# A change to a kernel

A Trainium2 kernel in raw Bass. Each change is traced through the code before it is run; then its result is given, and at the end why.

## The kernel

This version passes the check below. Parts that the changes do not touch are left out, as marked.

~~~python
from contextlib import ExitStack
import concourse.bass as bass
from concourse import mybir
F32 = mybir.dt.float32
I32 = mybir.dt.int32
ALU = mybir.AluOpType
ACT = mybir.ActivationFunctionType
AX = mybir.AxisListType
P = 128
EPS = 1e-5
class Step:
    def __init__(self, count, n, base=0, unroll=1, turn=None):
        self.count, self.n, self.base, self.unroll, self.turn = count, n, base, unroll, turn
    def number(self, k=0):
        return self.n + k if self.turn is None else self.turn * self.unroll + (self.base + self.n + k)
    def least(self, k=0):
        return self.base + self.n + k
    def there(self, k=0):
        return self.turn is not None or 0 <= self.n + k < self.count
    def of(self, size, k=0):
        use, place = divmod(self.n + k, size)
        if self.turn is None:
            return use, place
        return self.turn * (self.unroll // size) + (self.base // size + use), place
    def do(self, stage, k=0, ring=2):
        if self.there(k):
            stage(*self.of(2, k), *(self.of(ring, k) if ring != 2 else ()))
def run(eng, count, loops, behind, body):
    done = 0
    for begin, end, unroll in loops:
        assert begin % unroll == 0 and end % unroll == 0
        for n in range(done, begin):
            body(Step(count, n))
        with eng.Fori(0, (end - begin) // unroll) as turn:
            turn = eng.snap(turn)
            for n in range(unroll):
                body(Step(count, n, begin, unroll, turn))
        done = end
    for n in range(done, count + behind):
        body(Step(count, n))
def gnn_layer(nc, x, src, dst, edge_attr, W1_f, b1_f, W2_f, b2_f, W1_r, b1_r, W2_r, b2_r, Wn1, bn1, Wn2, bn2, out):
    N, D = x.shape
    E = src.shape[0]
    M = W2_f.shape[1]
    assert D == 64 and M == P
    SRC, DST = 0, 1
    JT = 2
    KB = 2 * JT
    NT = -(-E // (P * JT)) * JT
    NB = NT // JT
    PAIRS = NB // 2
    TB = NT // 2
    TAIL = E - (NT - 1) * P
    RING = 4
    assert NB % 2 == 0 and 0 < TAIL < P and TB < P
    SPARE = N
    PAD = SPARE + KB * P
    ROWS = -(-(PAD + 2 * P) // P) * P
    ZC = (ROWS - N) * M // P
    G = 8
    WIN = G * P
    NW = -(-N // WIN)
    NRING = 4
    LASTP = (N - (NW - 1) * WIN) // G
    KEPT = NW // NRING
    MORE = 10
    MORE_FROM = KEPT - MORE
    assert NW % 2 == 0 and N % G == 0 and G * D == 2 * KB * D and 2 * KEPT <= PAIRS and 4 * KEPT <= NB
    table = nc.dram_tensor("table", (ROWS, M), F32, kind="Internal").ap()
    numbers = nc.dram_tensor("numbers", (2, NT * P), I32, kind="Internal").ap()
    behind_nodes = table[N:ROWS, :].rearrange("r m -> (r m)").rearrange("(p c) -> p c", p=P)
    with ExitStack() as ctx:
        def sb(name, shape, dt=F32):
            return ctx.enter_context(nc.sbuf_tensor(name, shape, dt))
        def sem(name):
            return ctx.enter_context(nc.semaphore(name))
        def sems(name):
            return [sem(f"{name}{s}") for s in range(2)]
        bank = [ctx.enter_context(nc.psum_tensor(f"bank{b}", [P, 512], F32)) for b in range(8)]
        ident = sb("ident", [P, P])
# ... lines 81 to 91 left out
        wn2 = sb("wn2", [P, D])
        b1 = sb("b1", [P, 2])
        b2 = sb("b2", [P, 2])
        b2_wide = sb("b2_wide", [P, 2, P])
        b2n = sb("b2n", [P, KB, M])
        bn1_col = sb("bn1_col", [P, 1])
        bn2_rows = sb("bn2_rows", [P, G, D])
        ends_int = sb("ends_int", [TB, 2, 2, P], I32)
        ends_row = sb("ends_row", [TB, 2, 2, P])
        ends_col = sb("ends_col", [P, NT, 2])
        def two(name, shape, dt=F32):
            return [sb(f"{name}{s}", [P] + shape, dt) for s in range(2)]
        edge_in = two("edge_in", [JT, D])
# ... lines 105 to 108 left out
        got_even = sb("got_even", [P, PAIRS, KB * D])
# ... lines 110 to 123 left out
        before = two("before", [KB])
# ... lines 125 to 128 left out
        nx = [sb(f"nx{p}", [P, G, D]) for p in range(NRING)]
        ntab = [same[p // 2][:, :, :].rearrange("p a b -> p (a b)")[:, p % 2 * G * M:(p % 2 + 1) * G * M]
                for p in range(NRING)]
        all_sums = sb("all_sums", [P, NW, G])
        all_rstd = sb("all_rstd", [P, NW, G])
        ncentred = two("ncentred", [G, D])
        nsquares = two("nsquares", [G, D])
        nvar = two("nvar", [G])
        nstd = two("nstd", [G])
        nh = [sb(f"nh{p}", [P, G, D]) for p in range(NRING)]
        nxb = two("nxb", [G, D])
        nxh = [sb(f"nxh{p}", [P, G, D]) for p in range(NRING)]
        kept_more = sb("kept_more", [P, MORE, G * D])
        nturned = two("nturned", [G // 2 * P])
        nhidden = two("nhidden", [G * P])
        nout = two("nout", [G, D])
        s_params = sem("params_in")
# ... lines 146 to 164 left out
        s_centred = sems("centred_ready")
# ... lines 166 to 171 left out
        s_turned = sems("turned_ready")
# ... lines 173 to 189 left out
        b_centred = sems("b_centred_ready")
# ... lines 191 to 193 left out
        b_rstd = sems("b_rstd_ready")
# ... lines 195 to 197 left out
        b_product = sems("b_product_done")
        b_rows = sems("b_rows_ready")
        b_stored = sems("b_rows_stored")
        s_kept = sem("kept_windows_in")
        n_x = [sem(f"n_x_in{p}") for p in range(NRING - 1)]
        n_tab = [sem(f"n_table_in{p}") for p in range(NRING)]
        n_centred = sems("n_centred_ready")
        n_h = sems("n_h_ready")
        n_xb = sems("n_x_plus_bias")
        n_xh = sems("n_x_plus_h")
        n_turned = sems("n_table_transposed")
        n_hidden = sems("n_hidden_ready")
        n_l2 = sems("n_layer2_done")
        n_out = sems("n_out_ready")
        n_stored = sems("n_stored")
        N_PARAMS = 15
        block = ctx.enter_context(nc.Block())
        def first(i):
            return isinstance(i, int) and i == 0
        def in_ring(w, k):
            place = w.of(NRING, k)[1]
            return not (place == NRING - 1 or place == 1 and MORE_FROM <= w.least(k) // NRING < KEPT)
        def wait_for_x(eng, w, k):
            turn, place = w.of(NRING, k)
            if in_ring(w, k):
                missing = MORE if place == 1 and w.least(k) // NRING >= KEPT else 0
                eng.wait_ge(n_x[place], 16 * (turn + 1 - missing))
            elif first(turn):
                eng.wait_ge(s_kept, 16 * (KEPT + MORE))
        def window_of_x(w, k):
            turn, place = w.of(NRING, k)
            if in_ring(w, k):
                return nx[place][:, :, :]
            if place == 1:
                return kept_more[:, bass.ds(turn - MORE_FROM, 1), :].rearrange("p a (g d) -> p (a g) d", d=D)
            return got_even[:, bass.ds(2 * turn, 2), :].rearrange("p a (g d) -> p (a g) d", d=D)
        @block.sync
        def _(sp):
            def param(to, of):
                sp.dma_start(to, of).then_inc(s_params, 16)
            def set_up():
                for k in range(NRING):
                    Step(NW, 0).do(load_x_begin, k, ring=NRING)
                for half in range(2):
                    sp.dma_start(wn1_h[half * D:(half + 1) * D, half, :], Wn1[M:M + D, :]).then_inc(s_wn1h, 16)
                sp.wait_ge(s_padded, 2)
                full = TB * P
                rest = (TB - 1) * P
                for end, a in ((SRC, src), (DST, dst)):
                    sp.dma_start(ends_int[:, end, 0, :], a[0:full].rearrange("(t p) -> t p", p=P)).then_inc(s_ends, 16)
                    sp.dma_start(ends_int[0:TB - 1, end, 1, :],
                                 a[full:full + rest].rearrange("(t p) -> t p", p=P)).then_inc(s_ends, 16)
                    sp.dma_start(ends_int[TB - 1:TB, end, 1, 0:TAIL],
                                 a[full + rest:E].rearrange("(t p) -> t p", t=1)).then_inc(s_ends, 16)
                param(w2[:, 0, :], W2_r)
                param(w2[:, 1, :], W2_f)
                param(wn1_agg[:, :], Wn1[0:M, :])
                param(b2[:, 0:1], b2_r.rearrange("(p a) -> p a", a=1))
                param(b2[:, 1:2], b2_f.rearrange("(p a) -> p a", a=1))
                param(w1_ends[:, 1, :], W1_f[0:2 * D, :])
                param(w1_ends[0:D, 0, :], W1_r[D:2 * D, :])
                param(w1_ends[D:2 * D, 0, :], W1_r[0:D, :])
                param(w1_edge[:, 0, :], W1_r[2 * D:3 * D, :])
                param(w1_edge[:, 1, :], W1_f[2 * D:3 * D, :])
                param(b1[:, 0:1], b1_r.rearrange("(p a) -> p a", a=1))
                param(b1[:, 1:2], b1_f.rearrange("(p a) -> p a", a=1))
                param(wn2[:, :], Wn2)
                param(bn1_col[:, :], bn1.rearrange("(p a) -> p a", a=1))
                for k in range(NRING, 6):
                    Step(NW, 0).do(load_x_begin, k, ring=NRING)
                param(bn2_rows[:, :, :], bn2.rearrange("(a b d) -> a b d", a=1, b=1).to_broadcast([P, G, D]))
                sp.wait_ge(s_ends, 6 * 16)
                for end in (SRC, DST):
                    sp.dma_start(numbers[end, :].rearrange("(b t p) -> t b p", b=2, p=P),
                                 ends_int[:, end, :, :]).then_inc(s_numbers, 16)
# ... lines 273 to 290 left out
            def node_rows(a, i, s):
                return a[bass.ds((2 * i + s) * WIN, WIN), :].rearrange("(p g) d -> p (g d)", g=G)
            def is_last(i, s):
                return isinstance(i, int) and 2 * i + s == NW - 1
            def last_rows(a):
                return a[(NW - 1) * WIN:N, :].rearrange("(p g) d -> p (g d)", g=G)
            def load_window(a, i, s, to, landed):
                if is_last(i, s):
                    sp.dma_start(to[0:LASTP, :], last_rows(a)).then_inc(landed, 16)
                else:
                    sp.dma_start(to, node_rows(a, i, s)).then_inc(landed, 16)
            def store_window(a, i, s, of, stored):
                if is_last(i, s):
                    sp.dma_start(last_rows(a), of[0:LASTP, :]).then_inc(stored, 16)
                else:
                    sp.dma_start(node_rows(a, i, s), of).then_inc(stored, 16)
            def flat(a):
                return a[:, :, :].rearrange("p g d -> p (g d)")
            def load_x_begin(i, s, turn, place):
                if not first(turn):
                    sp.wait_ge(b_centred[s], i - 1)
                load_window(x, i, s, flat(nx[place]), b_x[place])
            def store_rows(i, s):
                sp.wait_ge(b_rows[s], 2 * (i + 1))
                store_window(table[0:N, :], i, s, nhidden[s][:, :], b_stored[s])
            def begin(w):
                w.do(load_x_begin, 6, ring=NRING)
                w.do(store_rows, -1)
                if w.least() == 3:
                    sp.wait_ge(s_numbers, 32)
                    load(0, 0)
                    load(0, 1)
                    sp.wait_ge(s_zeros, 1)
                    sp.dma_start(behind_nodes, zeros[:, :]).then_inc(s_table0, 16)
            set_up()
            run(sp, NW, [(4, 88, 4)], 1, begin)
            def keep_window(v):
                sp.wait_ge(s_centred[0], 2 * v + 2)
                sp.dma_start(got_even[:, bass.ds(2 * v, 2), :].rearrange("p a c -> p (a c)"),
                             x[bass.ds((v * NRING + NRING - 1) * WIN, WIN), :].rearrange("(p g) d -> p (g d)", g=G)
                             ).then_inc(s_kept, 16)
            def batch(w):
                if w.least() >= 2:
                    w.do(load)
                v, rest = w.of(4)
                if rest == 3:
                    keep_window(v)
            for v in range(MORE):
                first_node = ((MORE_FROM + v) * NRING + 1) * WIN
                sp.dma_start(kept_more[:, v, :], x[first_node:first_node + WIN, :]
                             .rearrange("(p g) d -> p (g d)", g=G)).then_inc(s_kept, 16)
            run(sp, NB, [(4, 96, 4)], 0, batch)
            def load_x(w, k):
                if not w.there(k) or not in_ring(w, k):
                    return
                i, s = w.of(2, k)
                turn, place = w.of(NRING, k)
                if not first(turn):
                    sp.wait_ge(n_centred[s], i - 1)
                    sp.wait_ge(n_xb[s], i - 1)
                else:
                    for q in range(2):
                        sp.wait_ge(b_centred[q], NW // 2)
                load_window(x, i, s, flat(nx[place]), n_x[place])
            def load_table(i, s, turn, place):
                if not first(turn):
                    sp.wait_ge(n_turned[s], 2 * (i - 1))
                load_window(table[0:N, :], i, s, ntab[place], n_tab[place])
            def store(i, s):
                sp.wait_ge(n_out[s], i + 1)
                store_window(out, i, s, flat(nout[s]), n_stored[s])
            for k in range(NRING):
                load_x(Step(NW, 0), k)
            for s in range(2):
                sp.wait_ge(s_added[s], 16 * KB * PAIRS)
            for k in range(3):
                Step(NW, 0).do(load_table, k, ring=NRING)
            for k in range(NRING, 6):
                load_x(Step(NW, 0), k)
            def window(w):
                load_x(w, 6)
                w.do(load_table, 3, ring=NRING)
                w.do(store, -1)
            split = (MORE_FROM - 2) * NRING
            run(sp, NW, [(4, split, NRING), (split, 88, NRING)], 1, window)
            for s in range(2):
                sp.wait_ge(n_stored[s], 16 * (NW // 2))
        @block.gpsimd
        def _(pool):
# ... lines 380 to 382 left out
            pool.iota(spare[:, :], pattern=[[P, KB]], base=SPARE, channel_multiplier=1,
                      allow_small_or_imprecise_dtypes=True).then_inc(s_const, 1)
            pool.memset(ident[:, :], 0.0).then_inc(s_filled, 1)
            pool.memset(earlier[:, :], 1.0).then_inc(s_filled, 1)
            pool.wait_ge(s_filled, 2)
            pool.affine_select(out=ident[:, :], in_=ident[:, :], compare_op=ALU.not_equal, fill=1.0, base=0,
                               pattern=[[-1, P]], channel_multiplier=1).then_inc(s_const, 1)
# ... lines 390 to 392 left out
            def gather(to, numbers, landed, tiles=range(KB)):
                for k in tiles:
                    pool.indirect_dma_start(to[:, k * D:(k + 1) * D], None, x,
                                            bass.IndirectOffsetOnAxis(ap=numbers[:, k:k + 1], axis=0)
                                            ).then_inc(landed, 16)
# ... lines 398 to 412 left out
            def gather_odd(w):
                pair = w.of(2, 2 * RING)[0]
                turn, place = w.of(2 * RING, 2 * RING)
                place //= 2
                half = w.n % 2
                if half == 0:
                    pool.wait_ge(s_gat[place], turn)
                    pool.wait_ge(s_centred[1], pair - RING + 1)
                    pool.sem_inc(s_gathers_begun, 1)
                gather(got_odd[place][:, 0, :], gather_at[place], s_got[place],
                       range(half * JT, (half + 1) * JT))
            pool.wait_ge(s_first, 1)
            for i in range(PAIRS):
                if i < RING:
                    gather(got_odd[i][:, 0, :], gather_first[:, (2 * i + 1) * KB:(2 * i + 2) * KB], s_got[i])
                gather(got_even[:, i, :], gather_first[:, 2 * i * KB:(2 * i + 1) * KB], s_got_even)
            def batch(w):
                w.do(scatter)
                if w.there(2 * RING):
                    gather_odd(w)
            run(pool, NB, [(8, 88, 2 * RING)], 0, batch)
            def sum_x(w):
                i, s = w.of(2)
                turn, place = w.of(NRING)
                wait_for_x(pool, w, 0)
                if first(i) and s == 0:
                    pool.wait_ge(s_params, 16 * N_PARAMS)
                pool.tensor_tensor(nxb[s][:, :, :], window_of_x(w, 0), bn2_rows[:, :, :], ALU.add).then_inc(n_xb[s], 1)
                pool.wait_ge(n_xb[s], i + 1)
                pool.wait_ge(n_h[s], i + 1)
                if not first(turn):
                    pool.wait_ge(n_out[s], i - 1)
                pool.tensor_tensor(nxh[place][:, :, :], nxb[s][:, :, :], nh[place][:, :, :], ALU.add
                                   ).then_inc(n_xh[s], 1)
            split = MORE_FROM * NRING
            run(pool, NW, [(4, split, NRING), (split, 96, NRING)], 0, sum_x)
        @block.scalar
        def _(act):
            def square(i, s):
                act.wait_ge(s_centred[s], i + 1)
                if not first(i):
                    act.wait_ge(s_var[s], i)
                act.activation(squares[s][:, :, :], centred[s][:, :, :], ACT.Square,
                               scale=D ** -0.5).then_inc(s_squared[s], 1)
            def root(i, s):
                act.wait_ge(s_var[s], i + 1)
                act.activation(std[s][:, :], var[s][:, :], ACT.Sqrt, bias=eps[:, 0:1]).then_inc(s_std[s], 1)
            def copy_turned(i, s):
                act.wait_ge(s_turn[s], i + 1)
                if not first(i):
                    act.wait_ge(s_l1[s], i)
                act.copy(turned[s][:, :], bank[s][:, 0:JT * P]).then_inc(s_turned[s], 1)
                act.copy(turned_edge[s][:, :], bank[s][0:D, JT * P:2 * JT * P]).then_inc(s_turned[s], 1)
            def relu(i, s):
                act.wait_ge(s_l1[s], i + 1)
                if not first(i):
                    act.wait_ge(s_l2[s], i)
                for end in (SRC, DST):
                    act.activation(hidden[s][:, end, :], bank[2 + s][:, end * JT * P:(end + 1) * JT * P], ACT.Relu,
                                   bias=b1[:, end:end + 1]).then_inc(s_hidden[s], 1)
            def copy_sums(i, s):
                act.wait_ge(s_joined[s], i + 1)
                if not first(i):
                    act.wait_ge(s_added[s], 16 * KB * i)
                act.copy(to_send[s][:, :, :].rearrange("p k m -> p (k m)"), bank[6 + s][:, :]).then_inc(s_send[s], 1)
            def batch(w):
                w.do(root)
                w.do(relu, -1)
                w.do(square, 1)
                w.do(copy_sums, -2)
                w.do(copy_turned)
            def square_begin(i, s):
                act.wait_ge(b_centred[s], i + 1)
                if not first(i):
                    act.wait_ge(b_var[s], i)
                act.activation(nsquares[s][:, :, :], ncentred[s][:, :, :], ACT.Square,
                               scale=D ** -0.5).then_inc(b_squared[s], 1)
            def root_begin(i, s):
                act.wait_ge(b_var[s], i + 1)
                act.activation(nstd[s][:, :], nvar[s][:, :], ACT.Sqrt, bias=eps[:, 0:1]).then_inc(b_std[s], 1)
            def copy_begin(i, s):
                act.wait_ge(b_turn[s], i + 1)
                if not first(i):
                    act.wait_ge(b_product[s], i)
                act.copy(nturned[s][:, :], bank[s][:, :]).then_inc(b_turned[s], 1)
            def copy_rows(half):
                def copy(i, s):
                    act.wait_ge(b_product[s], i + 1)
                    if not first(i):
                        act.wait_ge(b_stored[s], 16 * i)
                    act.copy(nhidden[s][:, half * 512:(half + 1) * 512], bank[2 + 2 * s + half][:, :]
                             ).then_inc(b_rows[s], 1)
                return copy
            def begin(w):
                w.do(root_begin, 2)
                w.do(square_begin, 3)
                w.do(copy_begin, 1)
                w.do(copy_rows(0), -1)
                w.do(copy_rows(1), -1)
# ... lines 512 to 517 left out
            run(act, NW, [(4, 92, 4)], 1, begin)
            act.wait_ge(s_params, 16 * N_PARAMS)
            square(0, 0)
            run(act, NB, [(4, 96, 2)], 2, batch)
            def relu_nodes(i, s):
                act.wait_ge(n_turned[s], 2 * (i + 1))
                if not first(i):
                    act.wait_ge(n_l2[s], i)
                for odd in range(2):
                    act.activation(nhidden[s][:, odd * 512:odd * 512 + 512], bank[2 + 2 * s + odd][:, :], ACT.Relu,
                                   bias=bn1_col[:, 0:1]).then_inc(n_hidden[s], 1)
            run(act, NW, [(4, 96, 4)], 0, lambda w: w.do(relu_nodes))
        @block.tensor
        def _(pe):
            pe.wait_ge(s_const, 6)
            pe.wait_ge(s_rowf, 1)
            for end in (SRC, DST):
                for b in range(2):
                    c = (2 * end + b) * TB
                    last = pe.transpose(bank[6][:, c:c + TB], ends_row[:, end, b, :], ident[0:TB, 0:TB])
            last.then_inc(s_setup_pe, 1)
            pe.wait_ge(s_wn1h, 32)
            def turn_weights():
                pe.wait_ge(s_params, 16 * N_PARAMS)
                for end in (SRC, DST):
                    last = pe.transpose(bank[7][:, end * M:(end + 1) * M], w2[:, end, :], ident[:, :])
                last.then_inc(s_setup_pe, 1)
            def weight_products():
                pe.wait_ge(s_setup_ev, 3)
                pe.wait_ge(s_b2wide, 2)
                for end in (SRC, DST):
                    pe.matmul(bank[6][:, end * M:(end + 1) * M], w2t[:, end, :], wn1_agg[:, :], start=True, stop=True)
                for end in (SRC, DST):
                    last = pe.matmul(bank[6][:, (2 + end) * M:(3 + end) * M], b2_wide[:, end, :], wn1_agg[:, :],
                                     start=True, stop=True)
                last.then_inc(s_setup_pe, 1)
            def turn_begin(i, s, turn, place):
                pe.wait_ge(b_h[s], i + 1)
                if not first(i):
                    pe.wait_ge(b_turned[s], i)
                for q in range(G // 2):
                    last = pe.transpose(bank[s][:, q * P:(q + 1) * P],
                                        nh[place][:, 2 * q:2 * q + 2, :].rearrange("p g d -> p (g d)"), ident[:, :])
                last.then_inc(b_turn[s], 1)
            def product(i, s):
                pe.wait_ge(b_turned[s], i + 1)
                if not first(i):
                    pe.wait_ge(b_rows[s], 2 * i)
                for q in range(G // 2):
                    half, c = divmod(q * 2 * M, 512)
                    last = pe.matmul(bank[2 + 2 * s + half][:, c:c + 2 * M], nturned[s][:, q * P:(q + 1) * P],
                                     wn1_h[:, :, :].rearrange("p a m -> p (a m)"), start=True, stop=True)
                last.then_inc(b_product[s], 1)
            def begin(w):
                w.do(turn_begin, 1, ring=NRING)
                w.do(product)
                if w.least() == 1:
                    turn_weights()
                if w.least() == 3:
                    weight_products()
# ... lines 578 to 618 left out
            def join(i, s):
                pe.wait_ge(s_message[s], i + 1)
                pe.wait_ge(s_same[s], i + 1)
                if not first(i):
                    pe.wait_ge(s_send[s], i)
                for k in range(KB):
                    for o in range(k, KB):
                        last = pe.matmul(bank[6 + s][:, k * M:(k + 1) * M], same[s][:, o, k * P:(k + 1) * P],
                                         message[s][:, o, :], start=(o == k), stop=(o == KB - 1))
                last.then_inc(s_joined[s], 1)
            def batch(w):
                w.do(join, -2)
                w.do(turn)
                w.do(layer2, -1)
                w.do(layer1)
            run(pe, NB, [(4, 96, 2)], 2, batch)
            for s in range(2):
                pe.wait_ge(s_send[s], PAIRS)
                pe.wait_ge(s_message[s], PAIRS)
            def turn_table(i, s, turn, place):
                pe.wait_ge(n_tab[place], 16 * (turn + 1))
                if not first(i):
                    pe.wait_ge(n_hidden[s], 2 * i)
                for odd in range(2):
                    for q in range(G // 2):
                        g = 2 * q + odd
                        last = pe.transpose(bank[2 + 2 * s + odd][:, q * P:(q + 1) * P],
                                            ntab[place][:, g * M:(g + 1) * M], ident[:, :])
                    last.then_inc(n_turned[s], 1)
            def layer2_nodes(i, s):
                if not first(i):
                    pe.wait_ge(n_out[s], i)
                pe.wait_ge(n_hidden[s], 2 * (i + 1))
                for odd in range(2):
                    for q in range(G // 2):
                        g, c = 2 * q + odd, (odd * (G // 2) + q) * P
                        last = pe.matmul(bank[6 + s][:, g * D:(g + 1) * D], nhidden[s][:, c:c + P], wn2[:, :],
                                         start=True, stop=True)
                last.then_inc(n_l2[s], 1)
            def window(w):
                w.do(turn_table, ring=NRING)
                w.do(layer2_nodes, -1)
            run(pe, NW, [(4, 96, 4)], 1, window)
        @block.vector
        def _(dve):
            dve.memset(eps[:, :], EPS).then_inc(s_const, 1)
# ... lines 665 to 677 left out
            def copy_turned_weights():
                dve.wait_ge(s_params, 16 * N_PARAMS)
                for end in (SRC, DST):
                    dve.tensor_copy(b2_wide[:, end, :], b2[:, end:end + 1].to_broadcast([P, P])).then_inc(s_b2wide, 1)
                dve.wait_ge(s_setup_pe, 2)
                dve.tensor_copy(w2t[:, :, :].rearrange("p a m -> p (a m)"), bank[7][:, 0:2 * M]).then_inc(s_setup_ev, 1)
            def copy_weight_products():
                dve.wait_ge(s_setup_pe, 3)
                dve.tensor_copy(w2n[:, :, :].rearrange("p a m -> p (a m)"), bank[6][:, 0:2 * M]).then_inc(s_setup_ev, 1)
                for j in range(JT):
                    dve.tensor_copy(b2n[:, 2 * j:2 * j + 2, :].rearrange("p a m -> p (a m)"),
                                    bank[6][:, 2 * M:4 * M]).then_inc(s_setup_ev, 1)
            ends = ends_col[:, :, :].rearrange("p t e -> p (t e)")
            def gather_rows(w):
                place = w.of(2 * RING, 2 * RING)[1] // 2
                dve.tensor_copy(gather_at[place][:, :], gather_first[:, bass.ds(w.number(2 * RING + 1) * KB, KB)]
                                ).then_inc(s_gat[place], 1)
            def centre(w, k):
                i, s = w.of(2, k)
                if s == 0:
                    rows = got_even[:, bass.ds(i, 1), :]
                else:
                    turn, place = w.of(2 * RING, k)
                    rows = got_odd[place // 2][:, :, :]
                    dve.wait_ge(s_got[place // 2], 16 * KB * (turn + 1))
                rows = rows.rearrange("p a (k d) -> p (a k) d", d=D)
                if not first(i):
                    dve.wait_ge(s_h[s], i)
                dve.tensor_reduce(sums[s][:, :], rows, AX.X, ALU.add).then_inc(s_sums[s], 1)
                dve.wait_ge(s_sums[s], i + 1)
                dve.scalar_tensor_tensor(out=centred[s][:, :, :], in0=sums[s][:, :].to_broadcast([P, KB, D]),
                                         scalar=-1.0 / D, in1=rows, op0=ALU.mult, op1=ALU.add
                                         ).then_inc(s_centred[s], 1)
# ... lines 711 to 723 left out
            def variance(i, s):
                dve.wait_ge(s_squared[s], i + 1)
                dve.tensor_reduce(var[s][:, :], squares[s][:, :, :], AX.X, ALU.add).then_inc(s_var[s], 1)
# ... lines 727 to 738 left out
            def aim(i, s):
                dve.wait_ge(s_moved[s], i + 1)
                if not first(i):
                    dve.wait_ge(s_added[s], 16 * KB * i)
                dve.tensor_tensor(scatter_at[s][:, :], moved[s][:, :], ids[s][:, :], ALU.add).then_inc(s_sat[s], 1)
            def messages(i, s):
                dve.wait_ge(s_l2[s], i + 1)
                if not first(i):
                    dve.wait_ge(s_joined[s], i)
                dve.tensor_tensor(message[s][:, :, :].rearrange("p k m -> p (k m)"), bank[4 + s][:, :],
                                  b2n[:, :, :].rearrange("p k m -> p (k m)"), ALU.add).then_inc(s_message[s], 1)
            def normal(i, s):
                dve.wait_ge(s_std[s], i + 1)
                dve.reciprocal(rstd[s][:, :], std[s][:, :]).then_inc(s_rstd[s], 1)
                dve.wait_ge(s_rstd[s], i + 1)
                if not first(i):
                    dve.wait_ge(s_turn[s], i)
                dve.scalar_tensor_tensor(out=h_ends[s][:, :, :], in0=centred[s][:, :, :], scalar=0.0,
                                         in1=rstd[s][:, :].to_broadcast([P, KB, D]), op0=ALU.max, op1=ALU.mult
                                         ).then_inc(s_h[s], 1)
            def batch(w):
                w.do(variance)
                w.do(aim, -2)
                if w.there(1):
                    centre(w, 1)
                w.do(match, -1)
                w.do(normal)
                if w.n % 2 == 0 and w.there(2 * RING):
                    gather_rows(w)
                w.do(targets, -1)
                w.do(messages, -1)
            def of_window(a, i, s):
                return a[:, bass.ds(2 * i + s, 1), :].rearrange("p a g -> p (a g)")
            def sum_begin(i, s, turn, place):
                dve.wait_ge(b_x[place], 16 * (turn + 1))
                dve.tensor_reduce(of_window(all_sums, i, s), nx[place][:, :, :], AX.X, ALU.add).then_inc(b_sums[s], 1)
            def centre_begin(i, s, turn, place):
                dve.wait_ge(b_sums[s], i + 1)
                if not first(i):
                    dve.wait_ge(b_h[s], i)
                of_all = of_window(all_sums, i, s)
                dve.scalar_tensor_tensor(out=ncentred[s][:, :, :], in0=of_all.to_broadcast([P, G, D]),
                                         scalar=-1.0 / D, in1=nx[place][:, :, :], op0=ALU.mult, op1=ALU.add
                                         ).then_inc(b_centred[s], 1)
            def variance_begin(i, s):
                dve.wait_ge(b_squared[s], i + 1)
                dve.tensor_reduce(nvar[s][:, :], nsquares[s][:, :, :], AX.X, ALU.add).then_inc(b_var[s], 1)
            def invert_begin(i, s):
                dve.wait_ge(b_std[s], i + 1)
                dve.reciprocal(of_window(all_rstd, i, s), nstd[s][:, :]).then_inc(b_rstd[s], 1)
            def normal_begin(i, s, turn, place):
                dve.wait_ge(b_rstd[s], i + 1)
                of_all = of_window(all_rstd, i, s)
                if not first(turn):
                    dve.wait_ge(b_turn[s], i - 1)
                dve.scalar_tensor_tensor(out=nh[place][:, :, :], in0=ncentred[s][:, :, :], scalar=0.0,
                                         in1=of_all.to_broadcast([P, G, D]), op0=ALU.max, op1=ALU.mult
                                         ).then_inc(b_h[s], 1)
# ... lines 797 to 816 left out
            dve.wait_ge(s_setup_ev, 6)
            dve.wait_ge(s_const, 6)
            dve.wait_ge(s_got_even, 16 * KB * PAIRS)
            centre(Step(NB, 0), 0)
            run(dve, NB, [(8, 88, 2 * RING)], 2, batch)
            def centre_nodes(w, k):
                if not w.there(k):
                    return
                i, s = w.of(2, k)
                wait_for_x(dve, w, k)
                if not first(i):
                    dve.wait_ge(n_h[s], i)
                dve.scalar_tensor_tensor(out=ncentred[s][:, :, :],
                                         in0=all_sums[:, bass.ds(2 * i + s, 1), :].rearrange("p a g -> p (a g)")
                                         .to_broadcast([P, G, D]),
                                         scalar=-1.0 / D, in1=window_of_x(w, k), op0=ALU.mult, op1=ALU.add
                                         ).then_inc(n_centred[s], 1)
            def normal_nodes(i, s, turn, place):
                dve.wait_ge(n_centred[s], i + 1)
                if not first(turn):
                    dve.wait_ge(n_xh[s], i - 1)
                dve.scalar_tensor_tensor(out=nh[place][:, :, :], in0=ncentred[s][:, :, :], scalar=0.0,
                                         in1=all_rstd[:, bass.ds(2 * i + s, 1), :].rearrange("p a g -> p (a g)")
                                         .to_broadcast([P, G, D]), op0=ALU.max, op1=ALU.mult).then_inc(n_h[s], 1)
            def output(i, s, turn, place):
                dve.wait_ge(n_l2[s], i + 1)
                dve.wait_ge(n_xh[s], i + 1)
                if not first(i):
                    dve.wait_ge(n_stored[s], 16 * i)
                dve.tensor_tensor(nout[s][:, :, :].rearrange("p g d -> p (g d)"), bank[6 + s][:, :],
                                  nxh[place][:, :, :].rearrange("p g d -> p (g d)"), ALU.add).then_inc(n_out[s], 1)
            def window(w):
                centre_nodes(w, 3)
                w.do(normal_nodes, 2, ring=NRING)
                w.do(output, -1, ring=NRING)
            for k in range(3):
                centre_nodes(Step(NW, 0), k)
                if k < 2:
                    Step(NW, 0).do(normal_nodes, k, ring=NRING)
            split = (MORE_FROM - 1) * NRING
            run(dve, NW, [(4, split, NRING), (split, 92, NRING)], 1, window)
_INS = ['x', 'src', 'dst', 'edge_attr_64', 'L0_gnn_W1_f', 'L0_gnn_b1_f', 'L0_gnn_W2_f', 'L0_gnn_b2_f',
        'L0_gnn_W1_r', 'L0_gnn_b1_r', 'L0_gnn_W2_r', 'L0_gnn_b2_r', 'L0_gnn_Wn1', 'L0_gnn_bn1', 'L0_gnn_Wn2',
        'L0_gnn_bn2']
def kernel(**inputs):
# ... lines 862 to 867 left out
    for name in _INS:
        a = _np.ascontiguousarray(inputs[name])
        arrays[f"in_{name}"] = a
        args.append(nc.dram_tensor(f"in_{name}", a.shape, _mybir.dt.from_np(a.dtype), kind="ExternalInput").ap())
    out = nc.dram_tensor("out_x", inputs["x"].shape, _mybir.dt.float32, kind="ExternalOutput").ap()
# ... lines 873 to 876 left out
~~~

## The check

Each version is built for the chip and then run in the instruction-level simulator with its race detector on. The run must end, and the outputs must be finite and agree with the reference within bounds. A version can fail by a data race, a semaphore race, a deadlock, NaN or inf, wrong values, a read of memory that it has not written, or a refusal by the build. The simulator fills memory that was never written with NaN and refuses most reads of bytes that still belong to an earlier tile.

## Change 1, to the kernel above

~~~diff
--- before.py
+++ after.py
@@ -95,7 +95,7 @@
         b2_wide = sb("b2_wide", [P, 2, P])
         b2n = sb("b2n", [P, KB, M])
         bn1_col = sb("bn1_col", [P, 1])
-        bn2_rows = sb("bn2_rows", [P, G, D])
+        bn2_col = sb("bn2_col", [P, 1])
         ends_int = sb("ends_int", [TB, 2, 2, P], I32)
         ends_row = sb("ends_row", [TB, 2, 2, P])
         ends_col = sb("ends_col", [P, NT, 2])
@@ -136,8 +136,7 @@
         nvar = two("nvar", [G])
         nstd = two("nstd", [G])
         nh = [sb(f"nh{p}", [P, G, D]) for p in range(NRING)]
-        nxb = two("nxb", [G, D])
-        nxh = [sb(f"nxh{p}", [P, G, D]) for p in range(NRING)]
+        nxh = [sb(f"nxh{p}", [P, G, D]) for p in range(NRING - 1)]
         kept_more = sb("kept_more", [P, MORE, G * D])
         nturned = two("nturned", [G // 2 * P])
         nhidden = two("nhidden", [G * P])
@@ -198,36 +197,31 @@
         b_product = sems("b_product_done")
         b_rows = sems("b_rows_ready")
         b_stored = sems("b_rows_stored")
-        s_kept = sem("kept_windows_in")
-        n_x = [sem(f"n_x_in{p}") for p in range(NRING - 1)]
+        e_means = sem("e_scaled_means_ready")
+        e_x = [sem(f"e_x_in{p}") for p in range(NRING)]
+        e_h = sems("e_h_ready")
+        e_xh = sems("e_x_plus_h")
+        e_stored = [sem(f"e_x_plus_h_stored{p}") for p in range(NRING - 1)]
+        n_x = [sem(f"n_x_plus_h_in{p}") for p in range(NRING - 1)]
         n_tab = [sem(f"n_table_in{p}") for p in range(NRING)]
-        n_centred = sems("n_centred_ready")
-        n_h = sems("n_h_ready")
-        n_xb = sems("n_x_plus_bias")
-        n_xh = sems("n_x_plus_h")
         n_turned = sems("n_table_transposed")
         n_hidden = sems("n_hidden_ready")
         n_l2 = sems("n_layer2_done")
+        n_biased = sems("n_layer2_biased")
+        n_back = sems("n_layer2_transposed")
         n_out = sems("n_out_ready")
         n_stored = sems("n_stored")
-        N_PARAMS = 15
+        N_PARAMS = 16
         block = ctx.enter_context(nc.Block())
         def first(i):
             return isinstance(i, int) and i == 0
         def in_ring(w, k):
             place = w.of(NRING, k)[1]
             return not (place == NRING - 1 or place == 1 and MORE_FROM <= w.least(k) // NRING < KEPT)
-        def wait_for_x(eng, w, k):
+        def skipped(w, k):
+            return MORE if w.of(NRING, k)[1] == 1 and w.least(k) // NRING >= KEPT else 0
+        def kept_slot(w, k):
             turn, place = w.of(NRING, k)
-            if in_ring(w, k):
-                missing = MORE if place == 1 and w.least(k) // NRING >= KEPT else 0
-                eng.wait_ge(n_x[place], 16 * (turn + 1 - missing))
-            elif first(turn):
-                eng.wait_ge(s_kept, 16 * (KEPT + MORE))
-        def window_of_x(w, k):
-            turn, place = w.of(NRING, k)
-            if in_ring(w, k):
-                return nx[place][:, :, :]
             if place == 1:
                 return kept_more[:, bass.ds(turn - MORE_FROM, 1), :].rearrange("p a (g d) -> p (a g) d", d=D)
             return got_even[:, bass.ds(2 * turn, 2), :].rearrange("p a (g d) -> p (a g) d", d=D)
@@ -265,7 +259,8 @@
                 param(bn1_col[:, :], bn1.rearrange("(p a) -> p a", a=1))
                 for k in range(NRING, 6):
                     Step(NW, 0).do(load_x_begin, k, ring=NRING)
-                param(bn2_rows[:, :, :], bn2.rearrange("(a b d) -> a b d", a=1, b=1).to_broadcast([P, G, D]))
+                for half in range(2):
+                    param(bn2_col[half * D:(half + 1) * D, :], bn2.rearrange("(p a) -> p a", a=1))
                 sp.wait_ge(s_ends, 6 * 16)
                 for end in (SRC, DST):
                     sp.dma_start(numbers[end, :].rearrange("(b t p) -> t b p", b=2, p=P),
@@ -324,34 +319,35 @@
                     sp.dma_start(behind_nodes, zeros[:, :]).then_inc(s_table0, 16)
             set_up()
             run(sp, NW, [(4, 88, 4)], 1, begin)
-            def keep_window(v):
-                sp.wait_ge(s_centred[0], 2 * v + 2)
-                sp.dma_start(got_even[:, bass.ds(2 * v, 2), :].rearrange("p a c -> p (a c)"),
-                             x[bass.ds((v * NRING + NRING - 1) * WIN, WIN), :].rearrange("(p g) d -> p (g d)", g=G)
-                             ).then_inc(s_kept, 16)
+            def load_x_edge(i, s, turn, place):
+                if not first(turn):
+                    sp.wait_ge(e_xh[s], i - 1)
+                else:
+                    sp.wait_ge(b_centred[s], NW // 2)
+                load_window(x, i, s, flat(nx[place]), e_x[place])
+            def store_xh(w, k):
+                if not w.there(k) or not in_ring(w, k):
+                    return
+                i, s = w.of(2, k)
+                sp.wait_ge(e_xh[s], i + 1)
+                place = w.of(NRING, k)[1]
+                store_window(out, i, s, flat(nxh[place]), e_stored[place])
             def batch(w):
                 if w.least() >= 2:
                     w.do(load)
-                v, rest = w.of(4)
-                if rest == 3:
-                    keep_window(v)
-            for v in range(MORE):
-                first_node = ((MORE_FROM + v) * NRING + 1) * WIN
-                sp.dma_start(kept_more[:, v, :], x[first_node:first_node + WIN, :]
-                             .rearrange("(p g) d -> p (g d)", g=G)).then_inc(s_kept, 16)
-            run(sp, NB, [(4, 96, 4)], 0, batch)
-            def load_x(w, k):
+                w.do(load_x_edge, 2, ring=NRING)
+                store_xh(w, -1)
+            for k in range(2):
+                Step(NW, 0).do(load_x_edge, k, ring=NRING)
+            run(sp, NB, [(4, MORE_FROM * NRING, 4), (MORE_FROM * NRING, 92, 4)], 1, batch)
+            def load_xh(w, k):
                 if not w.there(k) or not in_ring(w, k):
                     return
                 i, s = w.of(2, k)
                 turn, place = w.of(NRING, k)
                 if not first(turn):
-                    sp.wait_ge(n_centred[s], i - 1)
-                    sp.wait_ge(n_xb[s], i - 1)
-                else:
-                    for q in range(2):
-                        sp.wait_ge(b_centred[q], NW // 2)
-                load_window(x, i, s, flat(nx[place]), n_x[place])
+                    sp.wait_ge(n_out[s], i - 1)
+                load_window(out, i, s, flat(nx[place]), n_x[place])
             def load_table(i, s, turn, place):
                 if not first(turn):
                     sp.wait_ge(n_turned[s], 2 * (i - 1))
@@ -359,20 +355,23 @@
             def store(i, s):
                 sp.wait_ge(n_out[s], i + 1)
                 store_window(out, i, s, flat(nout[s]), n_stored[s])
+            for place, turns in ((0, KEPT + 1), (1, KEPT + 1 - MORE), (2, KEPT)):
+                sp.wait_ge(e_stored[place], 16 * turns)
+            for s in range(2):
+                sp.wait_ge(e_xh[s], NW // 2)
             for k in range(NRING):
-                load_x(Step(NW, 0), k)
+                load_xh(Step(NW, 0), k)
             for s in range(2):
                 sp.wait_ge(s_added[s], 16 * KB * PAIRS)
             for k in range(3):
                 Step(NW, 0).do(load_table, k, ring=NRING)
-            for k in range(NRING, 6):
-                load_x(Step(NW, 0), k)
             def window(w):
-                load_x(w, 6)
                 w.do(load_table, 3, ring=NRING)
-                w.do(store, -1)
-            split = (MORE_FROM - 2) * NRING
-            run(sp, NW, [(4, split, NRING), (split, 88, NRING)], 1, window)
+                w.do(store, -2)
+                if w.least() >= 2:
+                    load_xh(w, 2)
+            split = (MORE_FROM - 1) * NRING
+            run(sp, NW, [(4, split, NRING), (split, 92, NRING)], 2, window)
             for s in range(2):
                 sp.wait_ge(n_stored[s], 16 * (NW // 2))
         @block.gpsimd
@@ -431,21 +430,6 @@
                 if w.there(2 * RING):
                     gather_odd(w)
             run(pool, NB, [(8, 88, 2 * RING)], 0, batch)
-            def sum_x(w):
-                i, s = w.of(2)
-                turn, place = w.of(NRING)
-                wait_for_x(pool, w, 0)
-                if first(i) and s == 0:
-                    pool.wait_ge(s_params, 16 * N_PARAMS)
-                pool.tensor_tensor(nxb[s][:, :, :], window_of_x(w, 0), bn2_rows[:, :, :], ALU.add).then_inc(n_xb[s], 1)
-                pool.wait_ge(n_xb[s], i + 1)
-                pool.wait_ge(n_h[s], i + 1)
-                if not first(turn):
-                    pool.wait_ge(n_out[s], i - 1)
-                pool.tensor_tensor(nxh[place][:, :, :], nxb[s][:, :, :], nh[place][:, :, :], ALU.add
-                                   ).then_inc(n_xh[s], 1)
-            split = MORE_FROM * NRING
-            run(pool, NW, [(4, split, NRING), (split, 96, NRING)], 0, sum_x)
         @block.scalar
         def _(act):
             def square(i, s):
@@ -475,12 +459,30 @@
                 if not first(i):
                     act.wait_ge(s_added[s], 16 * KB * i)
                 act.copy(to_send[s][:, :, :].rearrange("p k m -> p (k m)"), bank[6 + s][:, :]).then_inc(s_send[s], 1)
+            def h_window(w, groups):
+                if not w.there():
+                    return
+                i, s = w.of(2)
+                turn, place = w.of(NRING)
+                if groups[0] == 0:
+                    act.wait_ge(e_x[place], 16 * (turn + 1))
+                    if not first(i):
+                        act.wait_ge(e_xh[s], i)
+                at = bass.ds(w.number(), 1)
+                for g in groups:
+                    last = act.activation(nh[s][:, g, :], nx[place][:, g, :], ACT.Relu,
+                                          bias=all_sums[:, at, g:g + 1].rearrange("p a g -> p (a g)"),
+                                          scale=all_rstd[:, at, g:g + 1].rearrange("p a g -> p (a g)"))
+                if groups[-1] == G - 1:
+                    last.then_inc(e_h[s], 1)
             def batch(w):
                 w.do(root)
                 w.do(relu, -1)
+                h_window(w, range(G // 2))
                 w.do(square, 1)
                 w.do(copy_sums, -2)
                 w.do(copy_turned)
+                h_window(w, range(G // 2, G))
             def square_begin(i, s):
                 act.wait_ge(b_centred[s], i + 1)
                 if not first(i):
@@ -518,7 +520,8 @@
             run(act, NW, [(4, 92, 4)], 1, begin)
             act.wait_ge(s_params, 16 * N_PARAMS)
             square(0, 0)
-            run(act, NB, [(4, 96, 2)], 2, batch)
+            act.wait_ge(e_means, 1)
+            run(act, NB, [(4, 96, 4)], 2, batch)
             def relu_nodes(i, s):
                 act.wait_ge(n_turned[s], 2 * (i + 1))
                 if not first(i):
@@ -526,7 +529,16 @@
                 for odd in range(2):
                     act.activation(nhidden[s][:, odd * 512:odd * 512 + 512], bank[2 + 2 * s + odd][:, :], ACT.Relu,
                                    bias=bn1_col[:, 0:1]).then_inc(n_hidden[s], 1)
-            run(act, NW, [(4, 96, 4)], 0, lambda w: w.do(relu_nodes))
+            def add_bias(i, s):
+                act.wait_ge(n_l2[s], i + 1)
+                if not first(i):
+                    act.wait_ge(n_back[s], i)
+                act.activation(nturned[s][:, :], bank[s][:, :], ACT.Identity,
+                               bias=bn2_col[:, 0:1]).then_inc(n_biased[s], 1)
+            def window(w):
+                w.do(relu_nodes)
+                w.do(add_bias, -1)
+            run(act, NW, [(4, 96, 4)], 1, window)
         @block.tensor
         def _(pe):
             pe.wait_ge(s_const, 6)
@@ -635,6 +647,7 @@
             for s in range(2):
                 pe.wait_ge(s_send[s], PAIRS)
                 pe.wait_ge(s_message[s], PAIRS)
+                pe.wait_ge(s_turned[s], 2 * PAIRS)
             def turn_table(i, s, turn, place):
                 pe.wait_ge(n_tab[place], 16 * (turn + 1))
                 if not first(i):
@@ -647,18 +660,25 @@
                     last.then_inc(n_turned[s], 1)
             def layer2_nodes(i, s):
                 if not first(i):
+                    pe.wait_ge(n_biased[s], i)
+                pe.wait_ge(n_hidden[s], 2 * (i + 1))
+                for c in range(0, 512, 256):
+                    for odd in range(2):
+                        last = pe.matmul(bank[s][odd * D:(odd + 1) * D, c:c + 256], wn2[:, :],
+                                         nhidden[s][:, odd * 512 + c:odd * 512 + c + 256], start=True, stop=True)
+                last.then_inc(n_l2[s], 1)
+            def turn_back(i, s):
+                pe.wait_ge(n_biased[s], i + 1)
+                if not first(i):
                     pe.wait_ge(n_out[s], i)
-                pe.wait_ge(n_hidden[s], 2 * (i + 1))
-                for odd in range(2):
-                    for q in range(G // 2):
-                        g, c = 2 * q + odd, (odd * (G // 2) + q) * P
-                        last = pe.matmul(bank[6 + s][:, g * D:(g + 1) * D], nhidden[s][:, c:c + P], wn2[:, :],
-                                         start=True, stop=True)
-                last.then_inc(n_l2[s], 1)
+                for q in range(G // 2):
+                    last = pe.transpose(bank[6 + s][:, q * P:(q + 1) * P], nturned[s][:, q * P:(q + 1) * P], ident[:, :])
+                last.then_inc(n_back[s], 1)
             def window(w):
                 w.do(turn_table, ring=NRING)
+                w.do(turn_back, -2)
                 w.do(layer2_nodes, -1)
-            run(pe, NW, [(4, 96, 4)], 1, window)
+            run(pe, NW, [(4, 96, 4)], 2, window)
         @block.vector
         def _(dve):
             dve.memset(eps[:, :], EPS).then_inc(s_const, 1)
@@ -767,6 +787,20 @@
                     gather_rows(w)
                 w.do(targets, -1)
                 w.do(messages, -1)
+                add_h(w, -1)
+            def add_h(w, k):
+                if not w.there(k):
+                    return
+                i, s = w.of(2, k)
+                turn, place = w.of(NRING, k)
+                dve.wait_ge(e_h[s], i + 1)
+                if not in_ring(w, k):
+                    to = kept_slot(w, k)
+                else:
+                    to = nxh[place][:, :, :]
+                    if not first(turn):
+                        dve.wait_ge(e_stored[place], 16 * (turn - skipped(w, k)))
+                dve.tensor_tensor(to, nx[place][:, :, :], nh[s][:, :, :], ALU.add).then_inc(e_xh[s], 1)
             def of_window(a, i, s):
                 return a[:, bass.ds(2 * i + s, 1), :].rearrange("p a g -> p (a g)")
             def sum_begin(i, s, turn, place):
@@ -817,44 +851,29 @@
             dve.wait_ge(s_setup_ev, 6)
             dve.wait_ge(s_const, 6)
             dve.wait_ge(s_got_even, 16 * KB * PAIRS)
+            for s in range(2):
+                dve.wait_ge(b_rstd[s], NW // 2)
+            dve.scalar_tensor_tensor(out=all_sums[:, :, :], in0=all_sums[:, :, :], scalar=-1.0 / D,
+                                     in1=all_rstd[:, :, :], op0=ALU.mult, op1=ALU.mult).then_inc(e_means, 1)
             centre(Step(NB, 0), 0)
-            run(dve, NB, [(8, 88, 2 * RING)], 2, batch)
-            def centre_nodes(w, k):
+            run(dve, NB, [(8, MORE_FROM * NRING, 2 * RING), (MORE_FROM * NRING, 88, 2 * RING)], 2, batch)
+            def output(w, k):
                 if not w.there(k):
                     return
                 i, s = w.of(2, k)
-                wait_for_x(dve, w, k)
-                if not first(i):
-                    dve.wait_ge(n_h[s], i)
-                dve.scalar_tensor_tensor(out=ncentred[s][:, :, :],
-                                         in0=all_sums[:, bass.ds(2 * i + s, 1), :].rearrange("p a g -> p (a g)")
-                                         .to_broadcast([P, G, D]),
-                                         scalar=-1.0 / D, in1=window_of_x(w, k), op0=ALU.mult, op1=ALU.add
-                                         ).then_inc(n_centred[s], 1)
-            def normal_nodes(i, s, turn, place):
-                dve.wait_ge(n_centred[s], i + 1)
-                if not first(turn):
-                    dve.wait_ge(n_xh[s], i - 1)
-                dve.scalar_tensor_tensor(out=nh[place][:, :, :], in0=ncentred[s][:, :, :], scalar=0.0,
-                                         in1=all_rstd[:, bass.ds(2 * i + s, 1), :].rearrange("p a g -> p (a g)")
-                                         .to_broadcast([P, G, D]), op0=ALU.max, op1=ALU.mult).then_inc(n_h[s], 1)
-            def output(i, s, turn, place):
-                dve.wait_ge(n_l2[s], i + 1)
-                dve.wait_ge(n_xh[s], i + 1)
+                turn, place = w.of(NRING, k)
+                if in_ring(w, k):
+                    dve.wait_ge(n_x[place], 16 * (turn + 1 - skipped(w, k)))
+                    xh = nx[place][:, :, :]
+                else:
+                    xh = kept_slot(w, k)
+                dve.wait_ge(n_back[s], i + 1)
                 if not first(i):
                     dve.wait_ge(n_stored[s], 16 * i)
-                dve.tensor_tensor(nout[s][:, :, :].rearrange("p g d -> p (g d)"), bank[6 + s][:, :],
-                                  nxh[place][:, :, :].rearrange("p g d -> p (g d)"), ALU.add).then_inc(n_out[s], 1)
-            def window(w):
-                centre_nodes(w, 3)
-                w.do(normal_nodes, 2, ring=NRING)
-                w.do(output, -1, ring=NRING)
-            for k in range(3):
-                centre_nodes(Step(NW, 0), k)
-                if k < 2:
-                    Step(NW, 0).do(normal_nodes, k, ring=NRING)
-            split = (MORE_FROM - 1) * NRING
-            run(dve, NW, [(4, split, NRING), (split, 92, NRING)], 1, window)
+                dve.tensor_tensor(nout[s][:, :, :], bank[6 + s][:, :].rearrange("p (g d) -> p g d", d=D), xh, ALU.add
+                                  ).then_inc(n_out[s], 1)
+            run(dve, NW, [(4, MORE_FROM * NRING, NRING), (MORE_FROM * NRING, 96, NRING)], 2,
+                lambda w: output(w, -2))
 _INS = ['x', 'src', 'dst', 'edge_attr_64', 'L0_gnn_W1_f', 'L0_gnn_b1_f', 'L0_gnn_W2_f', 'L0_gnn_b2_f',
         'L0_gnn_W1_r', 'L0_gnn_b1_r', 'L0_gnn_W2_r', 'L0_gnn_b2_r', 'L0_gnn_Wn1', 'L0_gnn_bn1', 'L0_gnn_Wn2',
         'L0_gnn_bn2']
~~~

### Trace

1. The hunks, in order.
- `bn2_rows` becomes `bn2_col` [P,1].
- `nxb` goes, `nxh` has 3 tiles.
- Semaphores: out go `s_kept`, `n_centred`, `n_h`, `n_xb`, `n_xh`; in come `e_means`, `e_x[4]`, `e_h`, `e_xh`, `e_stored[3]`, `n_biased`, `n_back`. `N_PARAMS` is 16.
- SP: two bias DMAs; `keep_window` and the `kept_more` loads go; `load_x_edge`, `store_xh`, `load_xh` come; loops re-split.
- Pool: `sum_x` goes.
- ACT: `h_window` in the edge batches (unroll 4), `add_bias` in the node phase.
- PE: wait on `s_turned`, new `layer2_nodes` into bank[s], `turn_back` into bank[6+s].
- DVE: `all_sums` rescaled in place, `add_h` in edge batches, `output` rewritten, `centre_nodes` and `normal_nodes` removed.

2. Sizes. The printed loop bounds and asserts fit NB = NW = 98, so KEPT = 24, MORE_FROM = 14, MORE_FROM*NRING = 56. The exact shapes are not printed; 98 is the working value, and the new edge-phase stages run on `NB` while handling `NW` windows. SBUF shrinks by about 8 KiB per partition. Semaphores grow by 7 (19 in, 12 out).

3. Parameters. The printed `param` calls before bn2 are 14; two bias halves give 16 = `N_PARAMS`. Partitions 0–63 and 64–127 of `bn2_col` are both written before `act.wait_ge(s_params, 16 * N_PARAMS)`.

4. Rescaling `all_sums`. Could a centring still read the old sums? `dve.wait_ge(b_rstd[s], NW // 2)` closes this: each inversion follows root, variance, square and centring of its window. The result is -sum/D*rstd, so `Relu(scale*x+bias)` is relu((x-mean)*rstd), the former h. ACT waits `e_means` before its batches. DVE issues the rescale before `centre(Step(NB, 0), 0)`, so ACT's earlier `square(0, 0)` makes no cycle.

5. `h_window`. Bias and scale are [P,1] SBUF pointers in fp32, which the Trainium skill allows on ScalarE. Their offset is a register expression in the loop; the Trainium skill does not say whether a pointer operand may be register-addressed, so a small doubt about the build remains. `nh[0]` and `nh[1]` were last read by PE in `turn_begin`; ACT's `copy_begin` waited `b_turn` for every window. Reuse waits `e_xh[s] >= i`, meaning the previous window of that parity was added. Only the eighth activation increments `e_h`; ScalarE's queue is strict FIFO per the skill's PSUM page, so it is issued after the other seven and carries a completion increment. The unroll of 4 makes `of(NRING)` valid.

6. `nx` ring in the edge phase. Windows 0–3 wait `b_centred[s] >= 49`, and each place holds windows of one parity, so all begin reads are over. Window 4 (i=2) waits `e_xh[0] >= 1`: window 0 is added, and that add followed `e_h`, so ACT has also read it. Middle window 58 (i=29) waits 28, covering window 54. Window 97 is loaded at n=95, after the loop's end of 92, so `is_last` is static. Its partitions past LASTP keep finite older data.

7. `store_xh` and skips. Window n-1 waits `e_xh >= i+1`. Loop one reaches window 54, so place 1 ends at 53, turn 13, in the ring. Loop two begins at 55; its place-1 step has least 57, turn 14, kept, through 89. The tail treats 93 as kept and 97 as stored. Totals: place 0 stores 25, place 1 stores 15, place 2 stores 24, exactly the final SP waits. `add_h` of window 97 waits 16*(24-10), the 14 earlier stores.

8. Kept slots. Window 4v+3 goes to `got_even` rows 2v and 2v+1 at DVE step 4v+4. Batch 4v+2, the last reader of those rows, was centred at step 4v+1, and its square and variance have since passed through ACT. The slots were filled behind `s_got_even`. The highest rows are 46 and 47 of 49. `kept_more` slots 0–9 are first written by `add_h`. DVE's loops split at 56, divisible by 8; loop one adds up to window 54, loop two starts at 55, agreeing with SP's map.

9. Can the edge phase lock? ACT step n needs window n-2 added (DVE step n-1) and window n loaded (SP step n-2). DVE step n-1 ends after `messages(n-2)`, which needs PE `layer2(n-2)` in step n-1, whose hidden comes from ACT's `relu` in step n-1, issued before that step's `h_window`. SP step n reaches `load(n)` after storing window n-2, from DVE step n-1; PE `turn` at step n uses it afterwards. At n=1, SP waits for window 0, and batches 0 and 1 were loaded in `begin`. All dependencies point backwards. The internals of `load`, `turn`, `layer1`, `layer2`, `match` and `targets` are left out.

10. Reading `out` back. SP waits every `e_stored` total and `e_xh >= 49` before the first `load_xh`, so DRAM rows have landed and `nx` is free. Window n+2 waits `n_out >= i-1`, the output of window n-2. The final store of a row follows `n_out`, which followed `n_x`, so it cannot overtake that load. Splits 52 (k=2) and 56 (k=-2) each put window 57 as the first kept one. Window 97 waits 16*(25-10), 15 loads: correct. Kept data written and read by DVE is ordered through `e_xh`, SP's table load, `n_tab`, PE and `n_back`.

11. Layer 2. bank[s] rows odd*64+d, column q*128+p hold group g=2q+odd. The output starts at partition 0 or 64, a legal column tile; no accumulation crosses the starts. `add_bias` uses the duplicated column. Each transpose puts the value at column q*128+odd*64+d = g*64+d, which `output` reads as (g d). Its inputs are one PSUM and one SBUF tensor.

12. Node-phase reuse. Is bank[s] still read by edge copies? `pe.wait_ge(s_turned[s], 2 * PAIRS)` answers that. Afterwards bank[s] waits `n_biased`, bank[6+s] waits `n_out`, `nturned` waits `n_back`, `nhidden` waits `n_l2`. `nturned`'s begin readers ended with `b_product`, seen by ACT in `copy_rows`. PE step n needs ACT step n-1 at most; ACT step n-1 needs PE step n-1. SP's `store(n-2)` needs PE step n, whose table was loaded at SP step n-3. No cycle.

13. Removed waits. Pool's `sum_x` waits guarded only its own buffers. `keep_window`'s `s_centred` guard is replaced by DVE order as in step 8. The removed `n_out` wait before layer 2 moved with bank[6+s] to `turn_back`.

14. Forecast: a pass. The riskiest new access is the reload of `nx` from `out`, closed by `sp.wait_ge(e_stored[place], 16 * turns)` and the `e_xh` waits after it. The residual doubt is the register-addressed bias and scale, and the unprinted stages.

Verdict before the run: it passes the check (chance of passing: 83 in 100).

### Result

The version passed the check. It also gave the right result on a Trainium2 chip.

## Why change 1 passed

A near version deadlocked:

~~~text
DeadlockException: Deadlock detected!
simulate(): machine quiescent with 14 timeline(s) still parked — deadlock:
  Core 0: SP waits for DVE, DVE waits for SP.
  The program has branches, so an instruction said to be still to come may never run.
  Core 0: SP is stuck at I-628 (DMACopy, kernel.py:296): n_out_ready0 (Sem230) is 1 and must be >= 2. DVE I-5665 (TensorTensor, kernel.py:873) would add 1, but DVE is stuck at it; 5 more instructions would add to it.
[cut]
~~~

From that version to this one:

~~~diff
--- before.py
+++ after.py
@@ -368,9 +368,9 @@
             def window(w):
                 w.do(load_table, 3, ring=NRING)
-                if w.least() >= 1:
-                    load_xh(w, 3)
-                w.do(store, -3)
+                w.do(store, -2)
+                if w.least() >= 2:
+                    load_xh(w, 2)
             split = (MORE_FROM - 1) * NRING
-            run(sp, NW, [(4, split, NRING), (split, 92, NRING)], 3, window)
+            run(sp, NW, [(4, split, NRING), (split, 92, NRING)], 2, window)
             for s in range(2):
                 sp.wait_ge(n_stored[s], 16 * (NW // 2))
~~~

The riskiest place is the SP node loop, where a load and a store can each depend on the same DVE instruction. `load_xh` for window n+2 waits `n_out[s] >= i - 1`, the output of window n-2. DVE's `output` of a window waits `n_stored[s] >= 16 * i`, the store two windows earlier.

Here `w.do(store, -2)` is issued before `load_xh(w, 2)` and waits for that same output n-2. The load therefore asks for nothing new. Output n-2 needs the store of n-4, issued at SP step n-2, so every dependency points backwards.

The near version put `load_xh(w, 3)` before `w.do(store, -3)`. At step 3 it loads window 6, i = 3, and needs `n_out[0] >= 2`: windows 0 and 2 output. Window 2's output needs window 0 stored, but that store stands behind the load. The message fits: `n_out_ready0` is 1 and must be >= 2, with SP and DVE waiting for each other. DVE's own semaphore is cut, so `n_stored` is likely, read from the code.

The kernel before the change had no such cycle: its `load_x` waited `n_centred` and `n_xb`, not `n_out`. The rule, that a queue must not hold a wait ahead of the instruction that lets it be met, comes from the code and the message.

The trace in hindsight. Step 10 came nearest: it placed `n_out >= i-1` at window n-2's output. Step 12 found no cycle and timed `store(n-2)` correctly, yet left out DVE's `n_stored` wait and the order of `store` and `load_xh`, the pair that decided the near version. Step 14 named the DRAM reload instead.

Step 13 is false in "guarded only its own buffers": the removed Pool waits also guarded reads of `window_of_x`, `bn2_rows` and `nh`. Those reads left with them, so nothing broke.

Step 9 rested partly on left-out stages, as it said. The pass settles step 5's doubt about register-addressed `bias` and `scale`; the chip run does too. The recounted 16 parameters, 25, 15 and 24 stores, and 15 place-1 loads hold.

To carry over. When a load on an in-order queue is made to wait for a compute result, check whether that result needs a store standing later on the same queue; run the first trip on which a buffer is reused.
